# A change to a kernel

A Trainium2 kernel in Tile. Each change is traced through the code before it is run; then its result is given, and at the end why.

## The inputs

The reference program's inputs, by name, type and shape:

~~~text
L0_attn_x: float32 [2, 4096, 256]
L0_attn_time_mix_k: float32 [256]
L0_attn_time_mix_v: float32 [256]
L0_attn_time_mix_r: float32 [256]
L0_attn_W_k: float32 [256, 256]
L0_attn_W_v: float32 [256, 256]
L0_attn_W_r: float32 [256, 256]
L0_attn_W_o: float32 [256, 256]
L0_attn_time_decay: float32 [256]
L0_attn_time_first: float32 [256]
L0_ffn_w1_w: float32 [1024, 256]
L0_ffn_w1_s: float32 [1024]
L0_ffn_w2_w: float32 [1024, 256]
L0_ffn_w2_s: float32 [1024]
L0_ffn_h1_w: float32 [1024, 1024]
L0_ffn_h1_s: float32 [1024]
L0_ffn_h2_w: float32 [1024, 1024]
L0_ffn_h2_s: float32 [1024]
L0_ffn_w3_w: float32 [256, 1024]
L0_ffn_w3_s: float32 [256]
~~~

## The kernel

This version passes the check below.

~~~python
from contextlib import ExitStack
import concourse.bass as bass
import concourse.tile as tile
from concourse import mybir
from concourse._compat import with_exitstack
F32 = mybir.dt.float32
F32R = mybir.dt.float32r
AF = mybir.ActivationFunctionType
ALU = mybir.AluOpType
P = 128
B, T, D, HID = 2, 4096, 256, 1024
TS = 512
ND = D // P
NH = HID // P
NT = T // TS
PIECE = 512
LN_EPS = 1e-5
NEG_CLAMP = -30.0
WKV_EPS = 1e-9
LOG_ZERO = -3.0e38
MK, MV, MR, DECAY, FIRST, S3 = (ND * n for n in range(6))
S1, S2, SH1, SH2 = (6 * ND + NH * n for n in range(4))
NVEC = 6 * ND + 4 * NH
@with_exitstack
def tile_rwkv_block(
    ctx: ExitStack,
    tc: tile.TileContext,
    x: bass.AP,
    vecs: bass.AP,
    w_attn: bass.AP,
    w1: bass.AP,
    w2: bass.AP,
    h1: bass.AP,
    h2: bass.AP,
    w3: bass.AP,
    out: bass.AP,
):
    nc = tc.nc
    flags = ctx.enter_context(tc.tile_pool(name="flags", bufs=1))
    with ExitStack() as inner:
        inexact = split_block(inner, tc, flags, x, vecs, w_attn, w1, w2, h1, h2, w3, out)
    count = nc.values_load(inexact, min_val=0, max_val=1)
    with tc.If(count > 0):
        with ExitStack() as inner:
            general_block(inner, tc, x, vecs, w_attn, w1, w2, h1, h2, w3, out)
def split_block(ctx, tc, flags, x, vecs, w_attn, w1, w2, h1, h2, w3, out):
    nc = tc.nc
    tensor, vector, scalar = nc.tensor, nc.vector, nc.scalar
    const = ctx.enter_context(tc.tile_pool(name="const", bufs=1))
    xpool = ctx.enter_context(tc.tile_pool(name="x", bufs=3))
    wide = ctx.enter_context(tc.tile_pool(name="wide", bufs=4))
    one = ctx.enter_context(tc.tile_pool(name="one", bufs=1))
    tmp = ctx.enter_context(tc.tile_pool(name="tmp", bufs=3))
    hid = ctx.enter_context(tc.tile_pool(name="hid", bufs=16))
    stream = ctx.enter_context(tc.tile_pool(name="stream", bufs=3))
    dram = ctx.enter_context(tc.tile_pool(name="dram", bufs=1, space=bass.MemoryType.DRAM))
    ps_attn = ctx.enter_context(tc.tile_pool(name="ps_attn", bufs=3, space=bass.MemoryType.PSUM))
    ps_sum = ctx.enter_context(tc.tile_pool(name="ps_sum", bufs=1, space=bass.MemoryType.PSUM))
    ps_ffn = ctx.enter_context(tc.tile_pool(name="ps_ffn", bufs=4, space=bass.MemoryType.PSUM))
    tiles = [(b, n) for b in range(B) for n in range(NT)]
    def hbm(t, b, n):
        return t[b, :, n * TS : (n + 1) * TS].rearrange("(h p) t -> p h t", p=P)
    def parts(i):
        n = 2 if i == 0 else 1
        return [slice(k * TS // n, (k + 1) * TS // n) for k in range(n)]
    def load_x(i):
        x_sb = xpool.tile([P, ND, TS], F32, tag="x", name="x_sb")
        for p, queue in zip(parts(i), (nc.sync, nc.scalar) if i == 0 else (nc.gpsimd,)):
            queue.dma_start(out=x_sb[:, :, p], in_=hbm(x, *tiles[i])[:, :, p])
        return x_sb
    loaded = {0: load_x(0)}
    vec = const.tile([P, NVEC], F32, name="vec")
    nc.sync.dma_start(out=vec, in_=vecs)
    wa_sb = const.tile([P, 4, ND, D], F32, name="wa_sb")
    nc.sync.dma_start(out=wa_sb, in_=w_attn)
    w1_sb = const.tile([P, ND, HID], F32R, name="w1_sb")
    w2_sb = const.tile([P, ND, HID], F32R, name="w2_sb")
    h1_sb = const.tile([P, NH, HID], F32R, name="h1_sb")
    w3_sb = const.tile([P, NH, D], F32R, name="w3_sb")
    h2_hbm = dram.tile([NH, P, NH, P], F32R, name="h2_hbm")
    for sb, src in ((w1_sb, w1), (w2_sb, w2), (h1_sb, h1)):
        nc.gpsimd.dma_start(out=sb, in_=src)
    for f in range(NH):
        nc.gpsimd.dma_start(out=h2_hbm[f], in_=h2[:, :, f * P : (f + 1) * P])
    nc.gpsimd.dma_start(out=w3_sb, in_=w3)
    mean_w = const.tile([P, P], F32, name="mean_w")
    vector.memset(mean_w, 1.0 / D)
    mean_wr = const.tile([P, P], F32R, name="mean_wr")
    scalar.activation(mean_wr, mean_w, AF.Copy)
    eps = const.tile([P, 1], F32, name="eps")
    vector.memset(eps, LN_EPS)
    unmix = const.tile([P, 3 * ND], F32, name="unmix")
    vector.tensor_scalar(unmix, vec[:, 0 : 3 * ND], -1.0, 1.0, ALU.mult, ALU.add)
    prev = const.tile([P, ND, 1], F32, name="prev")
    log_max = const.tile([P, ND], F32, name="log_max")
    numer = const.tile([P, ND], F32, name="numer")
    pieces = []
    for sb, src in ((w1_sb, w1), (w2_sb, w2), (h1_sb, h1), (w3_sb, w3)):
        n = src.shape[1] * src.shape[2] // PIECE
        sb, src = (t.rearrange("p a b -> p (a b)") for t in (sb, src))
        pieces += [(sb[:, k * PIECE : (k + 1) * PIECE], src[:, k * PIECE : (k + 1) * PIECE]) for k in range(n)]
    rounded = const.tile([P, len(pieces) + NH * (NH * P // PIECE)], F32, name="rounded")
    found = iter(range(rounded.shape[1]))
    def compare(kept, given, shape):
        raw = tmp.tile(shape, F32, tag="full", name="raw")
        nc.gpsimd.dma_start(out=raw, in_=given)
        j = next(found)
        vector.scalar_tensor_tensor(
            raw, raw, 1.0, kept.bitcast(F32), ALU.mult, ALU.not_equal, accum_out=rounded[:, j : j + 1]
        )
    def col(base, j):
        return vec[:, base + j : base + j + 1]
    def product(psum, weights, src):
        n = len(src)
        for c in range(n):
            tensor.matmul(psum, weights(c), src[c], start=c == 0, stop=c == n - 1)
    def split_product(psum, weights, src):
        n = len(src)
        for c in range(n):
            hi, lo = src[c]
            tensor.matmul(psum, weights(c), hi, start=c == 0, stop=False)
            tensor.matmul(psum, weights(c), lo, start=False, stop=c == n - 1)
    def split(hi, lo, full):
        scalar.activation(hi, full, AF.Copy)
        vector.tensor_tensor(lo, full, hi.bitcast(F32), ALU.subtract)
    def average(psum, both, busy):
        if busy:
            pieces = one.tile([P, 2, TS], F32R, tag="sums", name="sums")
            split(pieces[:, 0, :], pieces[:, 1, :], both)
            split_product(psum, lambda c: mean_wr, [(pieces[:, 0, :], pieces[:, 1, :])])
        else:
            tensor.matmul(psum, mean_w, both, start=True, stop=True)
    def layernorm(src, xc, tag, parts, busy):
        both = one.tile([P, TS], F32, tag=tag, name="both")
        mean = ps_sum.tile([P, TS], F32, tag="ps", name="mean")
        for p in parts:
            vector.tensor_tensor(both[:, p], src[:, 0, p], src[:, 1, p], ALU.add)
            average(mean[:, p], both[:, p], busy)
        for p in parts:
            for h in range(ND):
                vector.tensor_tensor(xc[:, h, p], src[:, h, p], mean[:, p], ALU.subtract)
        yield
        sq = wide.tile([P, ND, TS], F32, tag="wide", name="sq")
        var = ps_sum.tile([P, TS], F32, tag="ps", name="var")
        rstd = one.tile([P, TS], F32, tag=tag, name="rstd")
        for p in parts:
            scalar.activation(sq[:, :, p], xc[:, :, p], AF.Square)
            vector.tensor_tensor(sq[:, 0, p], sq[:, 0, p], sq[:, 1, p], ALU.add)
            average(var[:, p], sq[:, 0, p], busy)
        for p in parts:
            scalar.activation(rstd[:, p], var[:, p], AF.Sqrt, bias=eps)
        yield
        for p in parts:
            vector.reciprocal(rstd[:, p], rstd[:, p])
            for h in range(ND):
                vector.tensor_tensor(xc[:, h, p], xc[:, h, p], rstd[:, p], ALU.mult)
        yield
    def wkv(h, k, v, r, y, parts, first):
        w, u = col(DECAY, h), col(FIRST, h)
        lm = one.tile([P, TS + 1], F32, tag="lm", name="lm")
        num = one.tile([P, TS + 1], F32, tag="num", name="num")
        if first:
            vector.memset(lm[:, 0:1], LOG_ZERO)
            vector.memset(num[:, 0:1], 0.0)
        else:
            vector.tensor_copy(lm[:, 0:1], log_max[:, h : h + 1])
            vector.tensor_copy(num[:, 0:1], numer[:, h : h + 1])
        def after(p):
            return slice(p.start + 1, p.stop + 1)
        sc = one.tile([P, 2, TS], F32, tag="sc", name="sc")
        so = one.tile([P, 2, TS], F32, tag="so", name="so")
        for p in parts:
            vector.tensor_tensor_scan(
                lm[:, after(p)], w.to_broadcast([P, p.stop - p.start]), k[:, p], lm[:, p.start : p.start + 1],
                ALU.add, ALU.max,
            )
            vector.scalar_tensor_tensor(sc[:, 1, p], lm[:, p], w, k[:, p], ALU.add, ALU.subtract)
            vector.tensor_scalar(sc[:, 0, p], sc[:, 1, p], NEG_CLAMP, 0.0, ALU.max, ALU.min)
            vector.tensor_scalar(sc[:, 1, p], sc[:, 1, p], 0.0, -NEG_CLAMP, ALU.max, ALU.min)
            scalar.activation(sc[:, 0, p], sc[:, 0, p], AF.Exp)
            scalar.activation(sc[:, 1, p], sc[:, 1, p], AF.Exp, scale=-1.0)
            vector.scalar_tensor_tensor(so[:, 1, p], k[:, p], u, lm[:, p], ALU.add, ALU.subtract)
            vector.tensor_scalar(so[:, 1, p], so[:, 1, p], NEG_CLAMP, -NEG_CLAMP, ALU.max, ALU.min)
        vector.tensor_copy(log_max[:, h : h + 1], lm[:, TS:])
        for p in parts:
            scalar.activation(so[:, 0, p], so[:, 1, p], AF.Sigmoid, scale=-1.0)
            scalar.activation(so[:, 1, p], so[:, 1, p], AF.Sigmoid)
            scalar.activation(r[:, p], r[:, p], AF.Sigmoid)
        yield
        for p in parts:
            vector.tensor_tensor(sc[:, 1, p], sc[:, 1, p], v[:, p], ALU.mult)
            vector.tensor_tensor_scan(
                num[:, after(p)], sc[:, 0, p], sc[:, 1, p], num[:, p.start : p.start + 1], ALU.mult, ALU.add
            )
        vector.tensor_copy(numer[:, h : h + 1], num[:, TS:])
        yield
        for p in parts:
            vector.tensor_tensor(so[:, 0, p], so[:, 0, p], num[:, p], ALU.mult)
            vector.tensor_tensor(so[:, 1, p], so[:, 1, p], v[:, p], ALU.mult)
            vector.tensor_tensor(so[:, 0, p], so[:, 0, p], so[:, 1, p], ALU.add)
            vector.tensor_tensor(y[:, h, p], so[:, 0, p], r[:, p], ALU.mult)
        yield
    def normalise(i):
        x_sb = loaded.pop(i)
        if i + 1 < len(tiles):
            loaded[i + 1] = load_x(i + 1)
        xn = one.tile([P, ND, TS + 1], F32, tag="xn", name="xn")
        if tiles[i][1] == 0:
            vector.memset(xn[:, :, 0:1], 0.0)
        else:
            vector.tensor_copy(xn[:, :, 0:1], prev)
        yield from layernorm(x_sb, xn[:, :, 1:], "rstd1", parts(i), i > 0)
        vector.tensor_copy(prev, xn[:, :, TS:])
        normal[i] = (x_sb, xn)
    def attention(i):
        first, ps_of = tiles[i][1] == 0, parts(i)
        x_sb, xn = normal.pop(i)
        mixed = []
        for m in range(3):
            mx = wide.tile([P, ND, TS], F32, tag="wide", name="mx")
            for p in ps_of:
                for h in range(ND):
                    j = m * ND + h
                    if i == 0:
                        scalar.activation(mx[:, h, p], xn[:, h, p], AF.Copy, scale=unmix[:, j : j + 1])
                    else:
                        vector.tensor_scalar(mx[:, h, p], xn[:, h, p], unmix[:, j : j + 1], None, ALU.mult)
                    vector.scalar_tensor_tensor(
                        mx[:, h, p], xn[:, h, p.start + 1 : p.stop + 1], vec[:, j : j + 1], mx[:, h, p],
                        ALU.mult, ALU.add,
                    )
            mixed.append(mx)
            yield
        y = wide.tile([P, ND, TS], F32, tag="wide", name="y")
        for h in range(ND):
            kvr = []
            for m, name in enumerate("kvr"):
                ps = ps_attn.tile([P, TS], F32, tag="pa", name="ps_" + name)
                for p in ps_of:
                    product(
                        ps[:, p],
                        lambda c, m=m: wa_sb[:, m, c, h * P : (h + 1) * P],
                        [mixed[m][:, c, p] for c in range(ND)],
                    )
                kvr.append(ps)
            yield
            yield from wkv(h, *kvr, y, ps_of, first)
        for h in range(ND):
            ps = ps_attn.tile([P, TS], F32, tag="pa", name="ps_o")
            for p in ps_of:
                product(
                    ps[:, p],
                    lambda c: wa_sb[:, 3, c, h * P : (h + 1) * P],
                    [y[:, c, p] for c in range(ND)],
                )
                vector.tensor_tensor(x_sb[:, h, p], x_sb[:, h, p], ps[:, p], ALU.add)
        yield
        x2 = wide.tile([P, ND, TS], F32, tag="wide", name="x2")
        yield from layernorm(x_sb, x2, "rstd2", ps_of, i > 0)
        x2_hi = one.tile([P, ND, TS], F32R, tag="x2_hi", name="x2_hi")
        x2_lo = one.tile([P, ND, TS], F32R, tag="x2_lo", name="x2_lo")
        for p in ps_of:
            split(x2_hi[:, :, p], x2_lo[:, :, p], x2[:, :, p])
        got[i] = (x_sb, [(x2_hi[:, c, :], x2_lo[:, c, :]) for c in range(ND)])
    def hidden():
        return (
            hid.tile([P, TS], F32R, tag="hi", name="hi"),
            hid.tile([P, TS], F32R, tag="lo", name="lo"),
        )
    def ffn(i, x1, x2):
        checks = pieces[2 * (i - 1) : 2 * i] if i > 0 else []
        ha = []
        for f in range(NH):
            fs = slice(f * P, (f + 1) * P)
            pa = ps_ffn.tile([P, TS], F32, tag="pf", name="pa")
            split_product(pa, lambda c: w1_sb[:, c, fs], x2)
            pb = ps_ffn.tile([P, TS], F32, tag="pf", name="pb")
            split_product(pb, lambda c: w2_sb[:, c, fs], x2)
            full = tmp.tile([P, TS], F32, tag="full", name="gated")
            scalar.activation(full, pa, AF.Silu, scale=col(S1, f))
            vector.scalar_tensor_tensor(full, pb, col(S2, f), full, ALU.mult, ALU.mult)
            hi, lo = hidden()
            split(hi, lo, full)
            ha.append((hi, lo))
            yield
        for layer, scales in enumerate((SH1, SH2)):
            src, ha = ha, []
            for f in range(NH):
                fs = slice(f * P, (f + 1) * P)
                if layer == 1:
                    block = stream.tile([P, NH, P], F32R, tag="h2", name="h2_sb")
                    nc.sync.dma_start(out=block.bitcast(F32), in_=h2_hbm[f].bitcast(F32))
                ps = ps_ffn.tile([P, TS], F32, tag="pf", name="ph")
                split_product(ps, lambda c: block[:, c, :] if layer else h1_sb[:, c, fs], src)
                hi, lo = hidden()
                scalar.activation(hi, ps, AF.Gelu, scale=col(scales, f))
                full = tmp.tile([P, TS], F32, tag="full", name="full")
                scalar.activation(full, ps, AF.Gelu, scale=col(scales, f))
                vector.tensor_tensor(lo, full, hi.bitcast(F32), ALU.subtract)
                ha.append((hi, lo))
                if layer == 0 and f % 4 == 0 and checks:
                    compare(*checks.pop(), [P, PIECE])
                if layer == 1 and i == f + 1:
                    n = PIECE // P
                    for c in range(0, NH, n):
                        compare(block[:, c : c + n, :], h2[:, c : c + n, fs], [P, n, P])
                yield
        for h in range(ND):
            ps = ps_ffn.tile([P, TS], F32, tag="pf", name="po")
            split_product(ps, lambda c: w3_sb[:, c, h * P : (h + 1) * P], ha)
            vector.scalar_tensor_tensor(
                x1[:, h, :], ps, col(S3, h), x1[:, h, :], ALU.mult, ALU.add
            )
            yield
        nc.gpsimd.dma_start(out=hbm(out, *tiles[i]), in_=x1)
    def run(steps):
        for _ in steps:
            pass
    normal, got = {}, {}
    run(normalise(0))
    run(attention(0))
    run(normalise(1))
    for i in range(len(tiles)):
        ahead = attention(i + 1) if i + 1 < len(tiles) else iter(())
        further = normalise(i + 2) if i + 2 < len(tiles) else iter(())
        for step, _ in enumerate(ffn(i, *got.pop(i))):
            if step >= NH:
                next(ahead, None)
            if step > 2 * NH - 2 and step % 2:
                next(further, None)
        run(ahead)
        run(further)
    assert len(pieces) <= 2 * (len(tiles) - 1)
    total = flags.tile([P, 1], F32, name="total")
    vector.tensor_reduce(total, rounded, mybir.AxisListType.X, ALU.add)
    everywhere = ps_attn.tile([P, 1], F32, tag="pa", name="everywhere")
    tensor.matmul(everywhere, mean_w, total, start=True, stop=True)
    inexact = flags.tile([P, 1], mybir.dt.int32, name="inexact")
    vector.tensor_scalar(inexact, everywhere, 0.0, None, ALU.is_gt)
    return inexact[0:1, 0:1]
def general_block(
    ctx: ExitStack,
    tc: tile.TileContext,
    x: bass.AP,
    vecs: bass.AP,
    w_attn: bass.AP,
    w1: bass.AP,
    w2: bass.AP,
    h1: bass.AP,
    h2: bass.AP,
    w3: bass.AP,
    out: bass.AP,
):
    nc = tc.nc
    tensor, vector, scalar = nc.tensor, nc.vector, nc.scalar
    const = ctx.enter_context(tc.tile_pool(name="const", bufs=1))
    xpool = ctx.enter_context(tc.tile_pool(name="x", bufs=2))
    wide = ctx.enter_context(tc.tile_pool(name="wide", bufs=4))
    one = ctx.enter_context(tc.tile_pool(name="one", bufs=1))
    two = ctx.enter_context(tc.tile_pool(name="two", bufs=2))
    hid = ctx.enter_context(tc.tile_pool(name="hid", bufs=2))
    ps_attn = ctx.enter_context(tc.tile_pool(name="ps_attn", bufs=3, space=bass.MemoryType.PSUM))
    ps_ffn = ctx.enter_context(tc.tile_pool(name="ps_ffn", bufs=5, space=bass.MemoryType.PSUM))
    tiles = [(b, n) for b in range(B) for n in range(NT)]
    def hbm(t, b, n):
        return t[b, :, n * TS : (n + 1) * TS].rearrange("(h p) t -> p h t", p=P)
    def load_x(i):
        x_sb = xpool.tile([P, ND, TS], F32, tag="x", name="x_sb")
        nc.sync.dma_start(out=x_sb, in_=hbm(x, *tiles[i]))
        return x_sb
    loaded = {0: load_x(0)}
    vec = const.tile([P, NVEC], F32, name="vec")
    nc.sync.dma_start(out=vec, in_=vecs)
    wa_sb = const.tile([P, 4, ND, D], F32, name="wa_sb")
    nc.sync.dma_start(out=wa_sb, in_=w_attn)
    w1_sb = const.tile([P, ND, HID], F32, name="w1_sb")
    w2_sb = const.tile([P, ND, HID], F32, name="w2_sb")
    h1_sb = const.tile([P, NH, HID], F32, name="h1_sb")
    h2_sb = const.tile([P, NH, HID], F32, name="h2_sb")
    w3_sb = const.tile([P, NH, D], F32, name="w3_sb")
    for sb, src in ((w1_sb, w1), (w2_sb, w2), (h1_sb, h1), (h2_sb, h2), (w3_sb, w3)):
        nc.sync.dma_start(out=sb, in_=src)
    mean_w = const.tile([P, P], F32, name="mean_w")
    vector.memset(mean_w, 1.0 / D)
    eps = const.tile([P, 1], F32, name="eps")
    vector.memset(eps, LN_EPS)
    unmix = const.tile([P, 3 * ND], F32, name="unmix")
    vector.tensor_scalar(unmix, vec[:, 0 : 3 * ND], -1.0, 1.0, ALU.mult, ALU.add)
    prev = const.tile([P, ND, 1], F32, name="prev")
    log_max = const.tile([P, ND], F32, name="log_max")
    numer = const.tile([P, ND], F32, name="numer")
    def col(base, j):
        return vec[:, base + j : base + j + 1]
    def product(psum, weights, src):
        n = len(src)
        for c in range(n):
            tensor.matmul(psum, weights(c), src[c], start=c == 0, stop=c == n - 1)
    def layernorm(src, dst, xc):
        mean = ps_attn.tile([P, TS], F32, tag="pa", name="mean")
        product(mean, lambda c: mean_w, [src[:, h, :] for h in range(ND)])
        for h in range(ND):
            vector.tensor_tensor(xc[:, h, :], src[:, h, :], mean, ALU.subtract)
        yield
        sq = wide.tile([P, ND, TS], F32, tag="wide", name="sq")
        scalar.activation(sq, xc, AF.Square)
        var = ps_attn.tile([P, TS], F32, tag="pa", name="var")
        product(var, lambda c: mean_w, [sq[:, h, :] for h in range(ND)])
        rstd = one.tile([P, TS], F32, tag="rstd", name="rstd")
        scalar.activation(rstd, var, AF.Sqrt, bias=eps)
        yield
        vector.reciprocal(rstd, rstd)
        for h in range(ND):
            vector.tensor_tensor(dst[:, h, :], xc[:, h, :], rstd, ALU.mult)
        yield
    def wkv(h, k, v, r, y, first):
        w, u = col(DECAY, h), col(FIRST, h)
        lm = one.tile([P, TS + 1], F32, tag="lm", name="lm")
        num = one.tile([P, TS + 1], F32, tag="num", name="num")
        if first:
            vector.memset(lm[:, 0:1], LOG_ZERO)
            vector.memset(num[:, 0:1], 0.0)
        else:
            vector.tensor_copy(lm[:, 0:1], log_max[:, h : h + 1])
            vector.tensor_copy(num[:, 0:1], numer[:, h : h + 1])
        vector.tensor_tensor_scan(
            lm[:, 1:], w.to_broadcast([P, TS]), k, lm[:, 0:1], ALU.add, ALU.max
        )
        vector.tensor_copy(log_max[:, h : h + 1], lm[:, TS:])
        old, new = lm[:, :TS], lm[:, 1:]
        sc = two.tile([P, 2, TS], F32, tag="sc", name="sc")
        vector.scalar_tensor_tensor(sc[:, 0, :], old, w, new, ALU.add, ALU.subtract)
        vector.tensor_tensor(sc[:, 1, :], k, new, ALU.subtract)
        vector.tensor_scalar(sc, sc, NEG_CLAMP, None, ALU.max)
        scalar.activation(sc, sc, AF.Exp)
        peak = one.tile([P, TS], F32, tag="peak", name="peak")
        vector.scalar_tensor_tensor(peak, k, u, old, ALU.add, ALU.max)
        so = two.tile([P, 2, TS], F32, tag="sc", name="so")
        vector.tensor_tensor(so[:, 0, :], old, peak, ALU.subtract)
        vector.scalar_tensor_tensor(so[:, 1, :], k, u, peak, ALU.add, ALU.subtract)
        vector.tensor_scalar(so, so, NEG_CLAMP, None, ALU.max)
        scalar.activation(so, so, AF.Exp)
        yield
        vector.tensor_tensor(sc[:, 1, :], sc[:, 1, :], v, ALU.mult)
        vector.tensor_tensor_scan(
            num[:, 1:], sc[:, 0, :], sc[:, 1, :], num[:, 0:1], ALU.mult, ALU.add
        )
        vector.tensor_copy(numer[:, h : h + 1], num[:, TS:])
        den = one.tile([P, TS], F32, tag="den", name="den")
        vector.tensor_tensor(den, so[:, 0, :], so[:, 1, :], ALU.add)
        vector.tensor_scalar(den, den, WKV_EPS, None, ALU.add)
        yield
        vector.reciprocal(den, den)
        vector.tensor_tensor(so[:, 0, :], so[:, 0, :], num[:, :TS], ALU.mult)
        vector.tensor_tensor(so[:, 1, :], so[:, 1, :], v, ALU.mult)
        yield
        vector.tensor_tensor(so[:, 0, :], so[:, 0, :], so[:, 1, :], ALU.add)
        vector.tensor_tensor(so[:, 0, :], so[:, 0, :], den, ALU.mult)
        vector.tensor_tensor(y[:, h, :], so[:, 0, :], r, ALU.mult)
        yield
    def attention(i, got):
        first = tiles[i][1] == 0
        x_sb = loaded.pop(i)
        if i + 1 < len(tiles):
            loaded[i + 1] = load_x(i + 1)
        xn = one.tile([P, ND, TS + 1], F32, tag="xn", name="xn")
        if first:
            vector.memset(xn[:, :, 0:1], 0.0)
        else:
            vector.tensor_copy(xn[:, :, 0:1], prev)
        xc = wide.tile([P, ND, TS], F32, tag="wide", name="xc")
        yield from layernorm(x_sb, xn[:, :, 1:], xc)
        vector.tensor_copy(prev, xn[:, :, TS:])
        mixed = []
        for m in range(3):
            mx = wide.tile([P, ND, TS], F32, tag="wide", name="mx")
            for h in range(ND):
                j = m * ND + h
                part = one.tile([P, TS], F32, tag="part", name="part")
                vector.tensor_scalar(part, xn[:, h, :TS], unmix[:, j : j + 1], None, ALU.mult)
                vector.scalar_tensor_tensor(
                    mx[:, h, :], xn[:, h, 1:], vec[:, j : j + 1], part, ALU.mult, ALU.add
                )
            mixed.append([mx[:, h, :] for h in range(ND)])
            yield
        y = wide.tile([P, ND, TS], F32, tag="wide", name="y")
        for h in range(ND):
            kvr = []
            for m, name in enumerate("kvr"):
                ps = ps_attn.tile([P, TS], F32, tag="pa", name="ps_" + name)
                product(ps, lambda c, m=m: wa_sb[:, m, c, h * P : (h + 1) * P], mixed[m])
                sb = one.tile([P, TS], F32, tag=name, name=name)
                scalar.activation(sb, ps, AF.Sigmoid if name == "r" else AF.Copy)
                kvr.append(sb)
            yield
            yield from wkv(h, *kvr, y, first)
        x1 = two.tile([P, ND, TS], F32, tag="x1", name="x1")
        for h in range(ND):
            ps = ps_attn.tile([P, TS], F32, tag="pa", name="ps_o")
            product(
                ps,
                lambda c: wa_sb[:, 3, c, h * P : (h + 1) * P],
                [y[:, c, :] for c in range(ND)],
            )
            vector.tensor_tensor(x1[:, h, :], x_sb[:, h, :], ps, ALU.add)
        yield
        x2 = one.tile([P, ND, TS], F32, tag="x2", name="x2")
        yield from layernorm(x1, x2, x2)
        got[i] = (x1, x2)
    def ffn(i, x1, x2):
        src = [x2[:, c, :] for c in range(ND)]
        ha = hid.tile([P, NH, TS], F32, tag="hid", name="ha")
        for f in range(NH):
            fs = slice(f * P, (f + 1) * P)
            pa = ps_ffn.tile([P, TS], F32, tag="pf", name="pa")
            product(pa, lambda c: w1_sb[:, c, fs], src)
            pb = ps_ffn.tile([P, TS], F32, tag="pf", name="pb")
            product(pb, lambda c: w2_sb[:, c, fs], src)
            gate = two.tile([P, TS], F32, tag="gate", name="gate")
            scalar.activation(gate, pa, AF.Silu, scale=col(S1, f))
            vector.scalar_tensor_tensor(ha[:, f, :], pb, col(S2, f), gate, ALU.mult, ALU.mult)
            yield
        for weights, scales in ((h1_sb, SH1), (h2_sb, SH2)):
            src = [ha[:, c, :] for c in range(NH)]
            ha = hid.tile([P, NH, TS], F32, tag="hid", name="ha")
            for f in range(NH):
                ps = ps_ffn.tile([P, TS], F32, tag="pf", name="ph")
                product(ps, lambda c: weights[:, c, f * P : (f + 1) * P], src)
                scalar.activation(ha[:, f, :], ps, AF.Gelu, scale=col(scales, f))
                yield
        src = [ha[:, c, :] for c in range(NH)]
        for h in range(ND):
            ps = ps_ffn.tile([P, TS], F32, tag="pf", name="po")
            product(ps, lambda c: w3_sb[:, c, h * P : (h + 1) * P], src)
            vector.scalar_tensor_tensor(
                x1[:, h, :], ps, col(S3, h), x1[:, h, :], ALU.mult, ALU.add
            )
            yield
        nc.sync.dma_start(out=hbm(out, *tiles[i]), in_=x1)
    got = {}
    for _ in attention(0, got):
        pass
    for i in range(len(tiles)):
        ahead = attention(i + 1, got) if i + 1 < len(tiles) else iter(())
        for _ in ffn(i, *got.pop(i)):
            next(ahead, None)
        for _ in ahead:
            pass
def kernel(**inputs):
    import numpy as _np
    import concourse.bacc as _bacc
    import concourse.tile as _tile
    from concourse.bass_utils import run_bass_kernel_spmd as _run
    given = {k: _np.asarray(v) for k, v in inputs.items()}
    def vector(name):
        return given[name].reshape(-1, P).T
    def weights(name):
        w = given[name]
        return w.T.reshape(-1, P, w.shape[0]).transpose(1, 0, 2)
    arrays = {
        "x": given["L0_attn_x"].transpose(0, 2, 1),
        "vecs": _np.concatenate(
            [vector("L0_attn_time_" + n) for n in ("mix_k", "mix_v", "mix_r", "decay", "first")]
            + [vector(f"L0_ffn_{n}_s") for n in ("w3", "w1", "w2", "h1", "h2")],
            axis=1,
        ),
        "w_attn": _np.stack([weights("L0_attn_W_" + n) for n in "kvro"], axis=1),
    }
    for n in ("w1", "w2", "h1", "h2", "w3"):
        arrays[n] = weights(f"L0_ffn_{n}_w")
    arrays = {f"in_{n}": _np.ascontiguousarray(a) for n, a in arrays.items()}
    nc = _bacc.Bacc("TRN2", target_bir_lowering=False, num_devices=1)
    args = [nc.dram_tensor(n, a.shape, F32, kind="ExternalInput").ap() for n, a in arrays.items()]
    args.append(nc.dram_tensor("out", (B, D, T), F32, kind="ExternalOutput").ap())
    with _tile.TileContext(nc) as tc:
        tile_rwkv_block(tc, *args)
    r = _run(nc, [arrays], core_ids=[0])
    return _np.ascontiguousarray(_np.asarray(r.results[0]["out"]).transpose(0, 2, 1))
~~~

## The check

Each version is built for the chip and then run in the instruction-level simulator with its race detector on. The run must end, and the outputs must be finite and agree with the reference within bounds. A version can fail by a data race, a semaphore race, a deadlock, NaN or inf, wrong values, a read of memory that it has not written, or a refusal by the build. The simulator fills memory that was never written with NaN and refuses most reads of bytes that still belong to an earlier tile. Tile gives a tile its slot at its first write; tiles of one tag take their slots in the order in which the code first writes them, while other ready work may be reordered; a deadlock over slots is found when the kernel is built.

## Change 1, to the kernel above

~~~diff
--- before.py
+++ after.py
@@ -120,6 +120,20 @@
             hi, lo = src[c]
             tensor.matmul(psum, weights(c), hi, start=c == 0, stop=False)
             tensor.matmul(psum, weights(c), lo, start=False, stop=c == n - 1)
+    rows = [slice(q * P // 2, (q + 1) * P // 2) for q in range(2)]
+    def split_pair(psums, weights, src):
+        n = len(src)
+        for c in range(n):
+            for part in range(2):
+                for turn in range(2):
+                    for k in range(2):
+                        q = rows[(k + turn) % 2]
+                        tensor.matmul(
+                            psums[k], weights[k](c)[q, :], src[c][part][q, :],
+                            start=c == 0 and part == 0 and turn == 0,
+                            stop=c == n - 1 and part == 1 and turn == 1,
+                            tile_position=(q.start, 0),
+                        )
     def split(hi, lo, full):
         scalar.activation(hi, full, AF.Copy)
         vector.tensor_tensor(lo, full, hi.bitcast(F32), ALU.subtract)
@@ -273,9 +287,8 @@
         for f in range(NH):
             fs = slice(f * P, (f + 1) * P)
             pa = ps_ffn.tile([P, TS], F32, tag="pf", name="pa")
-            split_product(pa, lambda c: w1_sb[:, c, fs], x2)
             pb = ps_ffn.tile([P, TS], F32, tag="pf", name="pb")
-            split_product(pb, lambda c: w2_sb[:, c, fs], x2)
+            split_pair((pa, pb), (lambda c: w1_sb[:, c, fs], lambda c: w2_sb[:, c, fs]), x2)
             full = tmp.tile([P, TS], F32, tag="full", name="gated")
             scalar.activation(full, pa, AF.Silu, scale=col(S1, f))
             vector.scalar_tensor_tensor(full, pb, col(S2, f), full, ALU.mult, ALU.mult)
~~~

### Trace

1. The diff, hunk by hunk.
- Hunk 1 adds `rows`, which is `[slice(0, 64), slice(64, 128)]`, and the helper `split_pair`. It issues matmuls on 64-partition slices of the weights and of the source, with `tile_position=(q.start, 0)`, alternating between `psums[0]` and `psums[1]`.
- Hunk 2 removes the two `split_product` calls for `pa` and `pb` in `ffn` and calls `split_pair` once. It touches the PSUM tag `pf` (pool `ps_ffn`, 4 slots), `w1_sb`, `w2_sb`, `x2_hi` and `x2_lo`. No pool, tag or tile shape changes.

2. Shapes and operands. `weights[0](c)` is `w1_sb[:, c, fs]`, shape [128, 128]; `[q, :]` makes it [64, 128]. `src[c][part]` is `x2_hi[:, c, :]` or `x2_lo[:, c, :]`, shape [128, 512]; `[q, :]` makes it [64, 512]. Both start at partition `q.start`, 0 or 64, and both are F32R in SBUF. The output is the whole tile [128, 512] F32, 2048 bytes per partition, one bank, starting at partition 0. The Trainium skill, in "TensorE: Matmul & The Clock Gate", states that the row of the tile position must equal the start partition of both operands and the column must equal the start partition of the output, at 0, 32, 64 or 96. Positions (0, 0) and (64, 0) meet that. Whether float32r is accepted in a 64-row tile, the Trainium skill does not say; a refusal on that ground stays possible and is not shown by any printed line.

3. The loop by hand, with `n = 2`, so 2 × 2 × 2 × 2 = 16 matmuls per `f`, 8 into each bank. `q = rows[(k + turn) % 2]`.
- 1: c0, hi, turn 0, k0: `pa`, rows 0–63, start.
- 2: c0, hi, turn 0, k1: `pb`, rows 64–127, start.
- 3: c0, hi, turn 1, k0: `pa`, rows 64–127.
- 4: c0, hi, turn 1, k1: `pb`, rows 0–63.
- 5: c0, lo, turn 0, k0: `pa`, rows 0–63.
- 6: c0, lo, turn 0, k1: `pb`, rows 64–127.
- 7 and 8: c0, lo, turn 1: `pa` rows 64–127, `pb` rows 0–63.
- 9 to 14 repeat the pattern with c1.
- 15: c1, lo, turn 1, k0: `pa`, rows 64–127, stop.
- 16: c1, lo, turn 1, k1: `pb`, rows 0–63, stop.

4. Is the sum complete? `pa` receives, for each c in 0..1 and each of hi and lo, both row halves: 1 and 3 cover c0 hi, 5 and 7 c0 lo, 9 and 11 c1 hi, 13 and 15 c1 lo. `pb` receives the same with the halves swapped. The weight slice and the source slice use the same `q`, so the contraction covers all 256 channels twice, as `split_product` did. The lambdas read `fs` during the call, inside the same trip of `f`, so f = 0 uses columns 0:128 and f = 7 uses 896:1024. If the matmuls take effect one after another, the values are right up to the order of fp32 addition.

5. Do the start flags clear each other's bits? `start=c == 0 and part == 0 and turn == 0` is true for matmuls 1 and 2 only, one per tile. `pa` and `pb` are both live and each fills a bank, so they lie in different banks. Each start writes 128 partitions by 512 columns, hence the whole bank is cleared and set by its own first matmul. Neither group touches the other's bits.

6. Do the slots suffice? Before the change `pa` was first written, then `pb`, and both stayed live until `scalar.activation(full, pa, AF.Silu, ...)` and `vector.scalar_tensor_tensor(full, pb, ...)`. Now matmul 1 takes a slot for `pa` and matmul 2 one for `pb`. With `bufs=4`, f = 0 takes two slots, f = 1 the other two, and f = 2 needs those of f = 0. Their release depends on the Silu and the gating multiply of f = 0, which depend on matmuls 15 and 16 of f = 0, issued earlier. No cycle forms, and f = 7 hands over to the `ph` tiles in the same way.

7. Who writes the inputs before the first read? `x2_hi` and `x2_lo` are written on all 128 partitions by `split(x2_hi[:, :, p], x2_lo[:, :, p], x2[:, :, p])`, in two column halves for i = 0 and in one piece later. `w1_sb` and `w2_sb` are written whole by `nc.gpsimd.dma_start(out=sb, in_=src)`. These writers are on other engines or queues, and Tile places the semaphores for such reads. The row slices lie inside the written ranges.

8. Neighbours on TensorE: can two row tiles write one bank at once? Adjacent matmuls always differ in bank: 1 and 2 are `pa`/`pb`, 2 and 3 are `pb`/`pa`. The pairs two apart share a bank and differ in row tile: matmul 1 writes `pa` from rows 0–63, matmul 3 writes `pa` from rows 64–127, both over all four quadrants and all 512 columns. Matmuls 2 and 4 do the same on `pb`.

9. What keeps matmul 3 from writing while matmul 1 still writes? The page cited in step 2 gives matmuls program order in start and in end, and also has matmuls of different row groups run concurrently, starting about 4 ns apart. That order does not make the start of 3 follow the end of 1. A possible closing argument: 3 uses the same row tile as 2, so it streams after 2, and 2 started after 1. That places the first column of 3 roughly where 1 has just fed its last column. The drain of one matmul overlaps the fill of the next, so the argument is one of timing with a margin of nanoseconds, and no completion signal supports it. Between 3 (`pa`, rows 64–127) and 5 (`pa`, rows 0–63) the case is the mirror image, through matmul 4.

10. Is there a wait? The Trainium skill, in "PSUM — Partial Sum Buffer", states that different row tiles cannot access one bank at the same time, that software must synchronise them, and that two such TensorE writes into one bank and quadrant raise the collision error at 4 or more fp32 columns. Tile gives two TensorE instructions queue order only and does not guard writes from different row tiles into one bank. `split_pair` adds no semaphore, drain or manual dependency. Each bank switches row tile seven times per `f` with nothing but one foreign matmul in between.

11. The removed calls used all 128 rows per matmul and carried no wait of their own. The readers of `pa` and `pb` are unchanged and are ordered by Tile behind the writes, so no read hazard is added.

12. Weighing. Values, flags, slots and first reads close in steps 4 to 7. A build refusal for float32r in a row tile, or for the shared bank, would come first but rests on no printed line. The unsynchronised pair is present in the instruction stream on every schedule: matmuls 1 and 3 into `pa` at i = 0, f = 0. A pass would need the interleaving to count as separation. The forecast is a PSUM bank conflict reported as a data race at matmul 3 of the first `split_pair` call.

Verdict before the run: it fails with a data race (chance of passing: 27 in 100).

### Result

The version failed with a data race.

~~~text
PsumBankConflict: PSUM bank conflict (core 0): PE WRITE(pa_377) and the earlier PE WRITE(pa_377) both use PSUM bank 4, partitions 0-31, and nothing orders them: the earlier instruction is PE instruction #43 and engine PE is only synchronized with PE instructions through #40. PSUM collision: two Tensor Engine matmuls from different row tiles (stationary operands at SBUF partitions 0 and 64, tiling mode 64x128) write the same PSUM bank quadrant (partitions 0-127 and 0-127) without ordering. The PE array runs different row tiles of one tiling mode concurrently; on trn2 this is NRT error 1004 (PSUM_COLLISION) at 4 or more fp32 columns per matmul and silently wrong sums at 1-2 columns.
Prior Instruction I-379 :  PE Matmult wait:S[Activation_49]>=44 out=[dt.float32@pa_377_set:[[512, 128], [1, 512]]] in=[dt.float32r@x2_hi_342_set:[[1024, 64], [1, 512]], dt.float32r@w1_sb_97_set:[[2048, 64], [1, 128]]] start_tensor_calc=True stop_tensor_calc=False tile_size=(64, 128) tile_position=(0, 0) 
Current Instruction I-381 :  PE Matmult out=[dt.float32@pa_377_set:[[512, 128], [1, 512]]] in=[dt.float32r@x2_hi_342_set+65536:[[1024, 64], [1, 512]], dt.float32r@w1_sb_97_set+131072:[[2048, 64], [1, 128]]] start_tensor_calc=False stop_tensor_calc=False tile_size=(64, 128) tile_position=(64, 0) 
~~~

## Trying a fix

Steps 8 to 10 found it: I-379 (position 0, 0) is matmul 1 and I-381 (position 64, 0) matmul 3, both into `pa_377`, bank 4, unordered. `pb` has the same slip. Each row tile needs its own PSUM tile, and the halves need summing outside TensorE.

~~~diff
--- before.py
+++ after.py
@@ -128,9 +128,10 @@
                 for turn in range(2):
                     for k in range(2):
-                        q = rows[(k + turn) % 2]
+                        side = (k + turn) % 2
+                        q = rows[side]
                         tensor.matmul(
-                            psums[k], weights[k](c)[q, :], src[c][part][q, :],
-                            start=c == 0 and part == 0 and turn == 0,
-                            stop=c == n - 1 and part == 1 and turn == 1,
+                            psums[k][side], weights[k](c)[q, :], src[c][part][q, :],
+                            start=c == 0 and part == 0,
+                            stop=c == n - 1 and part == 1,
                             tile_position=(q.start, 0),
                         )
@@ -287,10 +288,15 @@
         for f in range(NH):
             fs = slice(f * P, (f + 1) * P)
-            pa = ps_ffn.tile([P, TS], F32, tag="pf", name="pa")
-            pb = ps_ffn.tile([P, TS], F32, tag="pf", name="pb")
+            pa = [ps_ffn.tile([P, TS], F32, tag="pf", name="pa") for _ in range(2)]
+            pb = [ps_ffn.tile([P, TS], F32, tag="pf", name="pb") for _ in range(2)]
             split_pair((pa, pb), (lambda c: w1_sb[:, c, fs], lambda c: w2_sb[:, c, fs]), x2)
             full = tmp.tile([P, TS], F32, tag="full", name="gated")
-            scalar.activation(full, pa, AF.Silu, scale=col(S1, f))
-            vector.scalar_tensor_tensor(full, pb, col(S2, f), full, ALU.mult, ALU.mult)
+            scalar.activation(full, pa[0], AF.Copy)
+            vector.tensor_tensor(full, full, pa[1], ALU.add)
+            linear = tmp.tile([P, TS], F32, tag="full", name="linear")
+            scalar.activation(linear, pb[0], AF.Copy)
+            vector.tensor_tensor(linear, linear, pb[1], ALU.add)
+            scalar.activation(full, full, AF.Silu, scale=col(S1, f))
+            vector.scalar_tensor_tensor(full, linear, col(S2, f), full, ALU.mult, ALU.mult)
             hi, lo = hidden()
             split(hi, lo, full)
~~~

Each bank now receives four matmuls of one row tile, so no two row tiles share one. The four tiles fill all 4 `pf` slots; the next trip waits for readers that depend only on earlier matmuls. `linear` takes a second of the 3 `full` slots without adding space, and no cycle shows. Each vector add reads one PSUM input. The remaining risk is how the race detector orders slot reuse across row tiles, which seems small. Chance of passing: 88 in 100.

The patched version passed the check.

The run confirms that one PSUM tile per row tile removes the conflict; the patched version was not run on a chip. The patch cures the fault and keeps the alternation of 64-row tiles. It gives up adding the row halves in PSUM, at two copies and two vector adds per `f`. It also gives up having all the tiles of two trips in PSUM at once, since one trip now takes all 4 `pf` slots.

## Why change 1 failed

The rule comes from the Trainium skill, "PSUM — Partial Sum Buffer": different row tiles cannot access one bank at the same time, and software must synchronise them. One matmul into another bank in between is not a synchronisation. Before the change every `split_product` matmul used all 128 rows, so no two row tiles existed and queue order sufficed.

On a chip, the page and the message give error 1004 when such writes overlap at 4 or more columns; here there are 512. Whether this interleaving overlaps in time is not run.

The trace in hindsight. Step 8 named the pair and step 10 decided the case with the row-tile rule and the missing wait; both hold. The counts hold too: 16 matmuls per `f`, 8 per bank, 7 row-tile switches per bank. The result settles the doubt of steps 2 and 12: the build accepted float32r operands with `tile_size=(64, 128)`. It settles step 9 for the checker only: the interleaved `pb` matmul does not count as ordering. The timing margin on a chip is not run. The sums of step 4 and the flags of step 5 were not tested by the failing run. The patched version passed with the same weight and source slices, but with a start flag in each of four tiles and the halves added on VectorE.

To carry over. When a change splits a contraction into row tiles with `tile_position`, list the row tile and the PSUM bank of every matmul. Two row tiles of one tiling mode writing the same bank and quadrant need a completion wait or an explicit drain between them or separate PSUM tiles; alternating with another bank orders nothing.
